# A change to a kernel

A Trainium2 kernel in raw Bass. Each change is traced through the code before it is run; then its result is given, and at the end why.

## The inputs

From the reference program:

~~~python
kernel_name = 'mk_decoder_preln_d2_seqx_r8_2d64e8'
~~~

The reference program's inputs, by name, type and shape:

~~~text
x: float32 [32, 64, 128]
ctx_512: float32 [32, 64, 64]
itok_BxS2xS_0_7: int32 [32, 64, 64]
L0_attn_wq: float32 [128, 128]
L0_attn_bq: float32 [128]
L0_attn_wk: float32 [128, 128]
L0_attn_bk: float32 [128]
L0_attn_wv: float32 [128, 128]
L0_attn_bv: float32 [128]
L0_attn_wo: float32 [128, 128]
L0_attn_bo: float32 [128]
L0_xattn_Wq: float32 [128, 1024]
L0_xattn_Wk: float32 [64, 1024]
L0_xattn_Wv: float32 [64, 1024]
L0_xattn_Wo: float32 [1024, 128]
L0_xattn_bo: float32 [128]
L0_ffn_W1: float32 [128, 32]
L0_ffn_b1: float32 [32]
L0_ffn_W2: float32 [32, 8]
L0_ffn_b2: float32 [8]
L0_ffn_Wa: float32 [8, 128, 512]
L0_ffn_Wb: float32 [8, 512, 128]
L1_attn_Wq: float32 [128, 128]
L1_attn_Wk: float32 [128, 128]
L1_attn_Wv: float32 [128, 128]
L1_attn_Wo: float32 [128, 128]
L1_attn_norm_w: float32 [16]
L1_xattn_proj_in: float32 [8, 256, 128]
L1_xattn_proj_out: float32 [8, 128, 256]
L1_ffn_Wr: float32 [128, 16]
L1_ffn_br: float32 [16]
L1_ffn_W1: float32 [16, 128, 512]
L1_ffn_W3: float32 [16, 128, 512]
L1_ffn_W2: float32 [16, 512, 128]
L1_ffn_gamma: float32 [16, 128]
L1_ffn_beta: float32 [16, 128]
~~~

## The kernel

This version passes the check below. Parts that the changes do not touch are left out, as marked.

~~~python
from contextlib import ExitStack
import numpy as np
import concourse.bass as bass
from concourse import mybir
from concourse.alu_op_type import AluOpType as ALU
ACT = mybir.ActivationFunctionType
AX = mybir.AxisListType
F32 = mybir.dt.float32
I32 = mybir.dt.int32
U32 = mybir.dt.uint32
B, S, D = 32, 64, 128
P = 128
T = B * S // P
EPS = 1e-5
H0, DH0 = 16, 8
HX, DX = 16, 64
CD = 64
JX = HX * CD // P
E0, F0, K0, R0 = 8, 512, 3, 32
H1, D1 = 8, 16
EX, FX = 8, 256
E1, F1, K1 = 16, 512, 2
SLOTS = (K1 * B * S + E1 * (P - 1)) // P + 1
CONST_WIDTHS = [P, P + H0, H1, P, P, E1, SLOTS]
G = 4
class Signal:
    def __init__(self, sem, base, per=1, unit=1, credit=0):
        self.sem, self.base, self.per, self.unit, self.credit = sem, base, per, unit, credit
        self.item, self.k = None, 0
    def did(self, instruction, n):
        self.item, self.k = n, self.k + 1 if n == self.item else 1
        assert self.k <= self.per
        instruction.then_inc(self.sem, self.unit)
        return self.at(n, self.k)
    def at(self, n, k=None):
        if n < -self.credit:
            return None
        return self, n, (self.per if k is None else k)
class Line(Signal):
    def __init__(self, sem, unit=1):
        super().__init__(sem, 0, 1, unit)
        self.count = 0
    def did(self, instruction):
        self.count += 1
        return super().did(instruction, Item(self.count - 1))
    def all(self):
        return self.at(Item(self.count - 1))
class Alternating:
    def __init__(self, even, odd):
        self.pair = even, odd
    def did(self, instruction, n):
        return self.pair[n.c % 2].did(instruction, n.half())
    def at(self, n):
        return self.pair[n.c % 2].at(n.half())
class Signals:
    def __init__(self, nc, ctx):
        self.nc, self.ctx, self.made, self.used = nc, ctx, {}, {}
    def new(self, count, per=1, unit=1, credit=0, queue="own"):
        kept = self.made.setdefault((unit, queue), [])
        k = self.used.setdefault((unit, queue), 0)
        if k == len(kept):
            kept.append([self.ctx.enter_context(self.nc.semaphore(f"{queue}_{unit}_{k}")), 0])
        self.used[(unit, queue)] = k + 1
        if credit:
            self.nc.vector.sem_inc(kept[k][0], credit * per * unit)
        base = kept[k][1] + credit * per * unit
        kept[k][1] = base + count * per * unit
        return Signal(kept[k][0], base, per, unit, credit)
    def alternating(self, count, per=1, queue="own"):
        return Alternating(self.new(-(-count // 2), per, 16, queue=queue), self.new(count // 2, per, 16, queue=queue))
    def recycle(self):
        self.used = {}
class Item:
    def __init__(self, c, i=None, scale=0):
        self.c, self.i, self.scale = c, i, scale
    def __sub__(self, d):
        return Item(self.c - d, self.i, self.scale)
    def __add__(self, d):
        return self - -d
    def half(self):
        return Item(self.c // 2, self.i, self.scale // 2)
    def __lt__(self, other):
        return self.c < other
    def __eq__(self, other):
        return other is not None and self.c == other.c and self.i is other.i
    def times(self, a, b=0):
        return self.c * a + b if self.i is None else self.i * (self.scale * a) + (self.c * a + b)
def after(engine, *marks):
    latest = {}
    for signal, n, k in filter(None, marks):
        reached = n.c * signal.per + k
        if signal not in latest or reached > latest[signal][0]:
            latest[signal] = reached, n
    for signal, (reached, n) in latest.items():
        u = signal.unit
        engine.wait_ge(signal.sem, n.times(signal.per * u, (reached - n.c * signal.per) * u + signal.base))
def pipeline(nc, count, steps, lead=0):
    depth = max(lag for lag, _ in steps)
    def at(m, parity, low=0, high=None):
        for lag, step in steps:
            if high is None or low <= m.c - lag < high:
                step(m - lag, (parity - lag) % 2)
    start = depth + 2
    passes = max(0, count - start) // 2
    for m in range(start):
        at(Item(m), m % 2, 0, count)
    if passes:
        with nc.Fori(0, passes) as i:
            for u in range(2):
                at(Item(start + u, i, 2), (start + u) % 2)
    for m in range(start + 2 * passes, count + depth):
        at(Item(m), m % 2, 0, count)
def build(nc, a, out, stages=6):
    a = dict(a)
    a["routes_w"] = nc.dram_tensor("routes_w", (B, E0), F32, kind="Internal").ap()
    for n in ("routed_rows", "expert_rows"):
        a[n] = nc.dram_tensor(n, (SLOTS * P, D), F32, kind="Internal").ap()
    ctx = ExitStack()
    with ctx:
        def sem(name):
            return ctx.enter_context(nc.semaphore(name))
        def sb(name, shape, dt=F32, at=None):
            return (at or ctx).enter_context(nc.sbuf_tensor(name, shape, dt))
        def twice(name, shape, dt=F32, at=None):
            return [sb(f"{name}{u}", shape, dt, at) for u in range(2)]
        PE, DVE, ACTE, POOL, SP = nc.tensor, nc.vector, nc.scalar, nc.gpsimd, nc.sync
        v = nc.vector
        signals = Signals(nc, ctx)
        new = signals.new
        bank = [ctx.enter_context(nc.psum_tensor(f"bank{k}", [P, 512], F32)) for k in range(8)]
        pe_line, dve_line, act_line, pool_line, sp_line = (Line(sem(f"{n}_line")) for n in ("pe", "dve", "act", "pool", "sp"))
        spare = sem("spare")
        def apart(engine, *marks):
            after(engine, *marks)
            engine.sem_inc(spare)
        def stage_end(keep=False):
            ends = [line.did(engine.drain()) for engine, line in
                    ((PE, pe_line), (DVE, dve_line), (ACTE, act_line), (POOL, pool_line))]
            for engine in (PE, DVE, ACTE, POOL, SP):
                after(engine, *ends)
            if not keep:
                signals.recycle()
        def chain(*instructions):
            for make in instructions:
                done = dve_line.did(make())
                after(DVE, done)
            return done
        def fill(dst, value):
            after(POOL, pool_line.all() if pool_line.count else None)
            return pool_line.did(nc.gpsimd.memset(dst, value))
        def loads(name):
            return Line(sem(name), 16)
        def load(line, dst, src, queue=SP):
            return line.did(queue.dma_start(dst, src))
        def row(src, parts=P):
            return src.rearrange("(o n) -> o n", o=1).to_broadcast([parts, src.shape[0]])
        X = sb("X", [P, T, D])
        HT = sb("HT", [P, T, P])
        consts = sb("consts", [P, a["consts"].shape[1]])
        at = iter(np.cumsum([0] + CONST_WIDTHS).tolist())
        ident, same_head0, head_of1, causal, before, ids, slot_start = (
            consts[:, c:c + w] for c, w in zip(at, CONST_WIDTHS))
        neghalf = sb("neghalf", [P, H1])
        h, hT = twice("h", [P, D]), twice("hT", [P, P])
        o_tok, oT = twice("o_tok", [P, D]), twice("oT", [P, P])
        stat, mv, ve, rstd = twice("stat", [P, 6]), twice("mv", [P, 2]), twice("ve", [P, 1]), twice("rstd", [P, 1])
        narrow_mem = sb("narrow_mem", [P, 2 * E0 * F0])
        wza = narrow_mem[:, 0:E0 * F0].rearrange("p (e f) -> p e f", e=E0)
        wzb = narrow_mem[:, E0 * F0:].rearrange("p (e c d) -> p e c d", e=E0, d=D)
        assert 2 * E0 * F0 == E1 * F1
        w2e = narrow_mem[:].rearrange("p (e d) -> p e d", d=D)
        w13 = sb("w13", [P, E1, 2 * F1])
        wpi, wpo = sb("wpi", [P, EX, FX]), sb("wpo", [P, EX, FX // P, D])
        rw1, rw2, rb1, rb2 = sb("rw1", [P, R0]), sb("rw2", [R0, E0]), sb("rb1", [R0, 1]), sb("rb2", [B, E0])
        wqk1, wv1, wo1, nw1 = sb("wqk1", [P, 2, D]), sb("wv1", [P, D]), sb("wo1", [P, D]), sb("nw1", [P, 1])
        wr, br = sb("wr", [P, E1]), sb("br", [P, E1])
        r_ld, a_ld, t_ld = loads("router_loaded"), loads("causal_weights_loaded"), loads("router1_loaded")
        first_ld, zones_ld, ens_ld = loads("first_loaded"), loads("zone_weights_loaded"), loads("ensemble_weights_loaded")
        experts_ld, narrow_ld = loads("expert_weights_loaded"), loads("expert_second_weights_loaded")
        out_st = loads("stored")
        x_view = a["x"].rearrange("b s d -> (b s) d").rearrange("(t p) d -> p t d", p=P)
        load(first_ld, X[:], x_view)
        load(first_ld, consts[:], a["consts"])
        neghalf_set = fill(neghalf[:], -0.5)
        class Norm:
            def __init__(self, turn_bank, keep=None, pool_step=None, count=T):
                self.bank, self.keep, self.pool_step = turn_bank, keep, pool_step
                self.stats, self.root, self.normed = new(count, 3), new(count), new(count)
                self.turned, self.moved = new(count), new(count)
                self.added = new(count) if pool_step else None
            def begin(self, n, u, *ready):
                after(DVE, *ready, self.normed.at(n - 2), self.stats.at(n - 2))
                x = X[:, n.times(1), :]
                apart(DVE, self.stats.did(v.bn_stats(stat[u][:], x), n))
                after(DVE, self.stats.did(v.bn_aggr(mv[u][:], stat[u][:]), n))
                after(DVE, self.root.at(n - 2))
                done = self.stats.did(v.tensor_scalar(ve[u][:], mv[u][:, 1:2], EPS, None, ALU.add), n)
                after(POOL, done, self.normed.at(n - 2))
                self.root.did(nc.gpsimd.tensor_tensor(rstd[u][:], ve[u][:], neghalf[:, 0:1], ALU.pow), n)
            def finish(self, n, u, *read):
                after(DVE, self.root.at(n), self.stats.at(n), self.turned.at(n - 2), self.added.at(n - 2) if self.added else None)
                x = X[:, n.times(1), :]
                normed = self.normed.did(v.tensor_scalar(h[u][:], x, mv[u][:, 0:1], rstd[u][:, 0:1],
                                                         ALU.subtract, ALU.mult), n)
                if self.added:
                    after(POOL, normed)
                    self.added.did(self.pool_step(n, u, x), n)
                after(PE, normed, self.moved.at(n - 1))
                turned = self.turned.did(nc.tensor.transpose(self.bank[:, 0:P], h[u][:], ident), n)
                after(ACTE, turned, *read)
                dst = hT[u][:] if self.keep is None else self.keep[:, n.times(1), :]
                self.moved.did(nc.scalar.activation(dst, self.bank[:, 0:P], ACT.Copy), n)
        w1 = ExitStack()
        wq0, wkv0, wo0 = sb("wq0", [P, D], at=w1), sb("wkv0", [P, 2 * D], at=w1), sb("wo0", [P, D], at=w1)
        bq0, bkv0, bo0 = sb("bq0", [P, 1], at=w1), sb("bkv0", [P, 2 * D], at=w1), sb("bo0", [P, D], at=w1)
        load(first_ld, wq0[:], a["L0_attn_wq"])
        load(first_ld, wkv0[:, 0:D], a["L0_attn_wk"])
        load(first_ld, wkv0[:, D:2 * D], a["L0_attn_wv"])
# ... lines 219 to 221 left out
        load(first_ld, bkv0[:, D:2 * D], row(a["L0_attn_bv"]), ACTE)
        load(first_ld, bo0[:], row(a["L0_attn_bo"]), ACTE)
        wqk = sb("wqk", [P, JX, P], at=w1)
        wvo = sb("wvo", [P, JX, D], at=w1)
        box = sb("box", [P, D], at=w1)
# ... lines 227 to 257 left out
        load(zones_ld, wza, a["L0_ffn_Wa"].rearrange("e d f -> d e f"))
        load(zones_ld, wzb.rearrange("p e c d -> p (e c) d"), a["L0_ffn_Wb"].rearrange("e (c p) d -> p (e c) d", p=P))
        load(ens_ld, wpi[:], a["proj_inT"])
        load(ens_ld, wpo[:].rearrange("p e c i -> p (e c) i"), a["proj_outT"].rearrange("e (c p) i -> p (e c) i", p=P))
        load(experts_ld, w13[:, :, 0:F1], a["L1_ffn_W1"].rearrange("e d f -> d e f"))
        load(experts_ld, w13[:, :, F1:], a["L1_ffn_W3"].rearrange("e d f -> d e f"))
        for u in range(2):
            fill(vones[u][:], 0.0)
            fill(vones[u][0:S, 0, D:], 1.0)
            fill(vones[u][S:P, 1, D:], 1.0)
        for engine in (PE, DVE, ACTE, POOL):
            after(engine, pool_line.all(), first_ld.all())
        norm = Norm(bank[0], pool_step=lambda n, u, x: nc.gpsimd.tensor_tensor(x, x, bo0[:], ALU.add))
        qkv_made, q_exp, k_exp = new(T, 2), new(T), new(T)
        kv_biased, q_mapped, k_mapped = new(T, 3), new(T, 2), new(T, 2)
        sums_made, sums_masked, applied, divided = new(T), new(T), new(T), new(T, 3)
        o_turned, o_moved, projected, streamed = new(T), new(T), new(T), new(T)
        def attn_project(n, u):
            after(PE, norm.moved.at(n), q_exp.at(n - 1), q_mapped.at(n - 1), kv_biased.at(n - 1))
            q = qkv_made.did(nc.tensor.matmul(bank[1][:, 0:P], wq0[:], hT[u][:], start=True, stop=True), n)
            kv = qkv_made.did(nc.tensor.matmul(bank[2][:, 0:2 * D], hT[u][:], wkv0[:], start=True, stop=True), n)
            after(ACTE, q, q_mapped.at(n - 2))
            q_e = q_exp.did(nc.scalar.activation(eq[u][:], bank[1][:, 0:P], ACT.Exp, bias=bq0[:, 0:1]), n)
            after(DVE, kv, k_mapped.at(n - 2), k_exp.at(n - 2), sums_made.at(n - 2))
            k_b = kv_biased.did(v.tensor_tensor(kb[u][:], bank[2][:, 0:D], bkv0[:, 0:D], ALU.add), n)
# ... lines 283 to 294 left out
        def attn_sums(n, u):
            after(PE, k_mapped.at(n), kv_biased.at(n), sums_masked.at(n - 1))
            m = sums_made.did(nc.tensor.matmul(bank[3][:, 0:2 * (D + H0)], kf[u][:], vones[u][:].rearrange("p a d -> p (a d)"),
                                               start=True, stop=True), n)
            after(DVE, m, applied.at(n - 2))
            sums_masked.did(v.tensor_tensor(
                kvsum[u][:], bank[3][:, 0:2 * (D + H0)].rearrange("p (a d) -> p a d", a=2),
                same_head0.unsqueeze(1).to_broadcast([P, 2, D + H0]), ALU.mult), n)
# ... lines 303 to 314 left out
        def attn_turn(n, u):
            after(PE, divided.at(n), o_moved.at(n - 1))
            m = o_turned.did(nc.tensor.transpose(bank[5][:, 0:P], o_tok[u][:], ident), n)
            after(ACTE, m, projected.at(n - 2))
            o_moved.did(nc.scalar.activation(oT[u][:], bank[5][:, 0:P], ACT.Copy), n)
        def attn_out(n, u):
            after(PE, o_moved.at(n), streamed.at(n - 1))
            m = projected.did(nc.tensor.matmul(bank[6][:, 0:P], oT[u][:], wo0[:], start=True, stop=True), n)
            after(DVE, m, norm.added.at(n))
            x = X[:, n.times(1), :]
            streamed.did(v.tensor_tensor(x, x, bank[6][:, 0:P], ALU.add), n)
# ... lines 326 to 343 left out
        if stages >= 2:
            w2 = ExitStack()
            qx = twice("qx", [P, JX, P], at=w2)
            pr = twice("pr", [P, HX, S], at=w2)
            prT = twice("prT", [P, JX, P], at=w2)
            ov = twice("ov", [P, JX, P], at=w2)
            ctxT = twice("ctxT", [P, 2, P], at=w2)
            ctxd = twice("ctxd", [P, 2, P], at=w2)
            top, tot = twice("top", [P, HX], at=w2), twice("tot", [P, HX], at=w2)
            for u in range(2):
                fill(ctxT[u][:], 0.0)
                fill(ctxd[u][:], 0.0)
            after(SP, pool_line.all())
            keys_in, vals_in = signals.alternating(T, 2, "keys"), signals.alternating(T, 2, "keys")
            norm = Norm(bank[6], pool_step=lambda n, u, x: nc.gpsimd.tensor_tensor(x, x, box[:], ALU.add))
            queried, q_moved = new(T, 2), new(T, 2)
            scored, shifted, raised = new(T, 2), new(T, 4), new(T, 2)
            summed, shared = new(T, 4), new(T, 2)
            p_turned, p_moved_act, p_moved_dve = new(T, 2), new(T), new(T)
            mixed, mix_moved_act, mix_moved_dve = new(T, 2), new(T), new(T)
            projected, streamed = new(T), new(T)
            def cross_load(n, u):
                after(SP, scored.at(n - 2))
                for g in range(2):
                    d = slice(g * S, (g + 1) * S)
                    keys_in.did(SP.dma_start(ctxT[u][d, :, d], a["ctxT"][bass.ds(n.times(2), 2)].rearrange("b c m -> c b m")), n)
                after(SP, mixed.at(n - 2))
                for g in range(2):
                    d = slice(g * S, (g + 1) * S)
                    vals_in.did(SP.dma_start(ctxd[u][d, :, d], a["ctx_512"][bass.ds(n.times(2), 2)].rearrange("b m c -> m b c")), n)
            def cross_query(n, u):
                after(PE, norm.moved.at(n), q_moved.at(n - 1))
                for k in range(2):
                    for j in range(4):
                        m = nc.tensor.matmul(bank[k][:, j * P:(j + 1) * P], wqk[:, 4 * k + j, :], hT[u][:], start=True, stop=True)
                    m = queried.did(m, n)
                    after(ACTE, m, scored.at(n - 2))
                    q_moved.did(nc.scalar.activation(qx[u][:, 4 * k:4 * k + 4, :], bank[k][:].rearrange("p (j n) -> p j n", j=4), ACT.Copy), n)
            def cross_score(n, u):
                after(PE, q_moved.at(n), keys_in.at(n), shifted.at(n - 1))
                for k in range(2):
# ... lines 385 to 395 left out
                    raised.did(nc.scalar.activation(pr[u][:, heads, :], pr[u][:, heads, :], ACT.Exp, scale=DX ** -0.5), n)
            def cross_share(n, u):
                for k in range(2):
                    heads = slice(8 * k, 8 * k + 8)
# ... lines 400 to 403 left out
                    shared.did(nc.gpsimd.tensor_tensor(pr[u][:, heads, :], pr[u][:, heads, :],
                                                       tot[u][:, heads].unsqueeze(2).to_broadcast([P, 8, S]), ALU.mult), n)
            def cross_turn(n, u):
                for k in range(2):
                    after(PE, shared.at(n, k + 1), mix_moved_act.at(n - 1), mix_moved_dve.at(n - 1))
# ... lines 409 to 417 left out
                    else:
                        after(DVE, m, mixed.at(n - 2))
                        p_moved_dve.did(v.tensor_copy(prT[u][:, 4:8, :], src), n)
            def cross_mix(n, u):
                after(PE, p_moved_act.at(n), p_moved_dve.at(n), vals_in.at(n))
                for b in range(2):
# ... lines 424 to 427 left out
                    if b == 0:
                        after(ACTE, m, projected.at(n - 2))
                        mix_moved_act.did(nc.scalar.activation(dst, src, ACT.Copy), n)
                    else:
                        after(DVE, m, projected.at(n - 2))
                        mix_moved_dve.did(v.tensor_copy(dst, src), n)
            def cross_out(n, u):
                after(PE, mix_moved_act.at(n), mix_moved_dve.at(n), streamed.at(n - 1))
                for j in range(JX):
                    m = nc.tensor.matmul(bank[7][:, 0:D], ov[u][:, j, :], wvo[:, j, :], start=(j == 0), stop=(j == JX - 1))
                after(DVE, projected.did(m, n), norm.added.at(n))
                x = X[:, n.times(1), :]
                streamed.did(v.tensor_tensor(x, x, bank[7][:, 0:D], ALU.add), n)
            pipeline(nc, T, [(0, cross_load), (0, norm.begin), (2, cross_share), (1, cross_query), (3, cross_out), (2, cross_turn),
                             (1, cross_score), (2, cross_mix), (0, lambda n, u: norm.finish(n, u, queried.at(n - 2)))])
            stage_end()
            w2.close()
        w1.close()
        def experts(count, chunks, w_up, w_down, hid, gate, gelu, beside=None):
            ups, outs = bank[0:4], bank[4:6]
            back = len(ups) // chunks
            total = T // G * count
            widened = new(total, chunks)
            by_act = new(total, chunks if gelu else chunks // 2, credit=back)
            by_dve = None if gelu else new(total, chunks // 2, credit=back)
            narrowed, streamed = new(total), new(total, G, credit=2)
            def widen(g, e, n):
                tokens = HT[:, bass.ds(g * G, G), :]
                for c in range(chunks):
                    up = ups[(e * chunks + c) % len(ups)]
                    act_reads = bool(gelu) or c % 2 == 0
                    after(PE, (by_act if act_reads else by_dve).at(n - back, c + 1 if gelu else None))
                    m = widened.did(nc.tensor.matmul(up[:], w_up[:, e, c * P:(c + 1) * P], tokens, start=True, stop=True), n)
                    dst = hid[e % 2][:, c, :]
                    if act_reads:
                        after(ACTE, m)
                        by_act.did(nc.scalar.activation(dst, up[:], gelu or ACT.Relu), n)
                    else:
                        after(DVE, m)
                        by_dve.did(v.tensor_scalar(dst, up[:], 0.0, None, ALU.max), n)
            def narrow(g, e, n):
                after(PE, by_act.at(n), None if gelu else by_dve.at(n), streamed.at(n - 2))
                o = outs[e % 2]
                for j in range(G):
                    for c in range(chunks):
                        m = nc.tensor.matmul(o[:, j * P:(j + 1) * P], hid[e % 2][:, c, j * P:(j + 1) * P], w_down[:, e, c, :],
                                             start=(c == 0), stop=(c == chunks - 1))
                after(DVE, narrowed.did(m, n), streamed.at(n - 1))
                for j in range(G):
                    x = X[:, g * G + j, :]
                    streamed.did(v.scalar_tensor_tensor(out=x, in0=o[:, j * P:(j + 1) * P], scalar=gate[:, g * G + j, e:e + 1],
                                                        in1=x, op0=ALU.mult, op1=ALU.add), n)
            with nc.Fori(0, T // G) as g:
                for e in range(count + 1):
                    if e < count:
                        widen(g, e, Item(e, g, count))
                    if e > 0:
                        narrow(g, e - 1, Item(e - 1, g, count))
                    if beside and e < count:
                        beside(g, e, Item(e, g, count))
# ... lines 488 to 492 left out
        gate = sb("gate", [P, T, EX], at=w5)
        load(g_ld, chosen[:], a["itok_tokens"].rearrange("(t p) k -> p t k", p=P))
        load(g_ld, weight[:], a["ctx_tokens"].rearrange("(t p) k -> p t k", p=P))
        if stages >= 3:
            w3 = ExitStack()
            sent, routes_ld = loads("routes_sent"), loads("routes_loaded")
            pooled = sb("pooled", [P, B], at=w3)
            rh, prob, one = sb("rh", [R0, B], at=w3), sb("prob", [B, E0], at=w3), sb("one", [B, 1], at=w3)
            best, best_atf = sb("best", [B, 8], at=w3), sb("best_atf", [B, 8], at=w3)
            best_at = sb("best_at", [B, 8], U32, at=w3)
            zone_b, picked0 = sb("zone_b", [B, E0], at=w3), sb("picked0", [B, E0], at=w3)
            zone_w = sb("zone_w", [P, T, E0], at=w3)
            ghid = twice("ghid", [P, F0 // P, G * P], at=w3)
            norm = Norm(bank[7], keep=HT, pool_step=lambda n, u, x: nc.gpsimd.tensor_tensor(x, x, h[u][:], ALU.add))
            summed = new(T)
            def pool_tokens(n, u):
                after(DVE, norm.moved.at(n))
                summed.did(v.tensor_reduce(pooled[:, bass.ds(n.times(2), 2)], HT[:, n.times(1), :].rearrange("p (b n) -> p b n", b=2),
                                           AX.X, ALU.add), n)
            pipeline(nc, T, [(0, norm.begin), (1, norm.finish), (2, pool_tokens)])
            stage_end()
            after(PE, r_ld.all())
            m = pe_line.did(nc.tensor.matmul(bank[0][0:R0, 0:B], rw1[:], pooled[:], start=True, stop=True))
            after(ACTE, m, r_ld.all())
            m = act_line.did(nc.scalar.activation(rh[:], bank[0][0:R0, 0:B], ACT.Tanh, bias=rb1[:, 0:1], scale=1.0 / S))
            after(PE, m)
            m = pe_line.did(nc.tensor.matmul(bank[1][0:B, 0:E0], rh[:], rw2[:], start=True, stop=True))
            after(DVE, m, r_ld.all())
            m = chain(lambda: v.tensor_tensor(prob[:], bank[1][0:B, 0:E0], rb2[:], ALU.add),
                      lambda: v.tensor_reduce(one[:], prob[:], AX.X, ALU.max),
                      lambda: v.tensor_scalar(prob[:], prob[:], one[:, 0:1], None, ALU.subtract))
            after(ACTE, m)
            after(DVE, act_line.did(nc.scalar.activation(prob[:], prob[:], ACT.Exp)))
            nc.scalar.preload_act_table(ACT.Gelu_apprx_tanh)
            chain(lambda: v.tensor_reduce(one[:], prob[:], AX.X, ALU.add),
                  lambda: v.reciprocal(one[:], one[:]),
                  lambda: v.tensor_scalar(prob[:], prob[:], one[:, 0:1], None, ALU.mult),
                  lambda: v.max(best[:], prob[:]),
                  lambda: v.max_index(best_at[:], best[:], prob[:]),
                  lambda: v.tensor_copy(best_atf[:], best_at[:]),
                  lambda: v.tensor_reduce(one[:], best[:, 0:K0], AX.X, ALU.add),
                  lambda: v.reciprocal(one[:], one[:]),
                  lambda: v.tensor_scalar(best[:], best[:], one[:, 0:1], None, ALU.mult))
            for k in range(K0):
# ... lines 537 to 539 left out
                if k > 0:
                    m = chain(lambda: v.tensor_tensor(zone_b[:], zone_b[:], picked0[:], ALU.add))
            after(SP, m)
            load(sent, a["routes_w"], zone_b[:])
            after(SP, sent.all())
            for g in range(2):
                load(routes_ld, zone_w[g * S:(g + 1) * S, :, :],
                     a["routes_w"].rearrange("(o t g) k -> g o t k", o=1, g=2)[g].to_broadcast([S, T, E0]))
        if stages >= 3:
            after(DVE, g_ld.all())
            for engine in (PE, DVE):
                after(engine, routes_ld.all(), zones_ld.all())
            assert E0 == EX
            gates = new(T // G * E0, 2, credit=1)
            def make_gate(g, e, n):
                tiles = bass.ds(g * G, G)
                after(DVE, gates.at(n - 1))
                after(DVE, gates.did(v.scalar_tensor_tensor(out=picked[:], in0=chosen[:, tiles, :], scalar=float(e),
                                                            in1=weight[:, tiles, :], op0=ALU.is_equal, op1=ALU.mult), n))
                gates.did(v.tensor_reduce(gate[:, tiles, e:e + 1], picked[:], AX.X, ALU.add), n)
            experts(E0, F0 // P, wza, wzb, ghid, zone_w, ACT.Gelu_apprx_tanh, make_gate)
            stage_end()
            load(narrow_ld, w2e, a["L1_ffn_W2"].rearrange("e (c p) d -> p (e c) d", p=P))
        if stages >= 4:
# ... lines 564 to 566 left out
            sm = twice("sm", [P, H1, P], at=w4)
            v1, o17 = twice("v1_", [P, H1, D1 + 1], at=w4), twice("o17_", [P, H1, D1 + 1], at=w4)
            dn, sq, on = twice("dn", [P, H1], at=w4), twice("sq", [P, H1, D1], at=w4), twice("on", [P, H1, D1], at=w4)
            for u in range(2):
                fill(v1[u][:], 1.0)
            after(DVE, a_ld.all())
            m = chain(lambda: v.tensor_scalar(wo1[:], wo1[:], nw1[:, 0:1], None, ALU.mult))
            for engine in (PE, ACTE, DVE):
                after(engine, a_ld.all(), pool_line.all(), m)
            W17 = H1 * (D1 + 1)
            PER_BANK = 3
            norm = Norm(bank[0])
            qkv_made, qkv_moved, spread = new(T), new(T, 3), new(T)
            scored, masked = new(T, 2), new(T, 2)
            mixed, taken = new(T), new(T, H1)
            divided, rooted, normed = new(T, 6), new(T), new(T)
            o_turned, o_moved, projected, streamed = new(T), new(T), new(T), new(T)
            def causal_project(n, u):
                after(PE, norm.moved.at(n), qkv_moved.at(n - 1))
                nc.tensor.matmul(bank[1][:, 0:P], wqk1[:, 0, :], hT[u][:], start=True, stop=True)
                nc.tensor.matmul(bank[1][:, P:2 * P], wqk1[:, 1, :], hT[u][:], start=True, stop=True)
                m = qkv_made.did(nc.tensor.matmul(bank[1][:, 2 * P:3 * P], hT[u][:], wv1[:], start=True, stop=True), n)
                after(ACTE, m, spread.at(n - 2), scored.at(n - 2), mixed.at(n - 2))
                q = qkv_moved.did(nc.scalar.activation(qT[u][:], bank[1][:, 0:P], ACT.Copy), n)
# ... lines 591 to 594 left out
                spread.did(nc.gpsimd.tensor_tensor(qh[u][:], qT[u][:].unsqueeze(1).to_broadcast([P, H1, P]),
                                                   head_of1.unsqueeze(2).to_broadcast([P, H1, P]), ALU.mult), n)
            def causal_score(n, u):
                after(PE, spread.at(n), qkv_moved.at(n), masked.at(n - 1))
                for k in range(2):
                    m = scored.did(nc.tensor.matmul(bank[2 + k][:], kT[u][:], qh[u][:, 4 * k:4 * k + 4, :].rearrange("p h n -> p (h n)"),
                                                    start=True, stop=True), n)
                    after(DVE, m, mixed.at(n - 2))
                    masked.did(v.tensor_tensor(sm[u][:, 4 * k:4 * k + 4, :], bank[2 + k][:].rearrange("p (h n) -> p h n", h=4),
                                               causal.unsqueeze(1).to_broadcast([P, 4, P]), ALU.mult), n)
            def causal_mix(n, u):
# ... lines 606 to 611 left out
                for hd, (bk, r) in enumerate(places):
                    c = r * W17 + hd * (D1 + 1)
                    taken.did(v.tensor_copy(o17[u][:, hd, :], bk[:, c:c + D1 + 1]), n)
            def causal_divide(n, u):
                row_sum = o17[u][:, :, D1]
                wide_dn = dn[u][:].unsqueeze(2).to_broadcast([P, H1, D1])
                after(DVE, taken.at(n), normed.at(n - 2), o_turned.at(n - 2))
                for make in (
# ... lines 620 to 626 left out
                    after(DVE, m)
            def causal_root(n, u):
                after(DVE, divided.at(n))
                m = rooted_in.did(v.tensor_scalar(dn[u][:], dn[u][:], 1.0 / D1, EPS, ALU.mult, ALU.add), n)
                after(POOL, m)
                rooted.did(nc.gpsimd.tensor_tensor(dn[u][:], dn[u][:], neghalf[:, 0:H1], ALU.pow), n)
            rooted_in = new(T)
            def causal_turn(n, u):
                after(DVE, rooted.at(n))
                m = normed.did(v.tensor_tensor(on[u][:], on[u][:], dn[u][:].unsqueeze(2).to_broadcast([P, H1, D1]), ALU.mult), n)
                after(PE, m, streamed.at(n - 1))
                m = o_turned.did(nc.tensor.transpose(bank[7][:, 0:P], on[u][:].rearrange("p h d -> p (h d)"), ident), n)
                after(ACTE, m, projected.at(n - 2))
                o_moved.did(nc.scalar.activation(oT[u][:], bank[7][:, 0:P], ACT.Copy), n)
            def causal_out(n, u):
                after(PE, o_moved.at(n))
                m = projected.did(nc.tensor.matmul(bank[7][:, P:2 * P], oT[u][:], wo1[:], start=True, stop=True), n)
                after(DVE, m)
                x = X[:, n.times(1), :]
                streamed.did(v.tensor_tensor(x, x, bank[7][:, P:2 * P], ALU.add), n)
            pipeline(nc, T, [(0, norm.begin), (3, causal_turn), (1, causal_project), (2, causal_mix),
                             (0, lambda n, u: norm.finish(n, u, qkv_made.at(n - 2))),
                             (2, causal_divide), (2, causal_root), (1, causal_score), (3, causal_out)])
            stage_end()
            w4.close()
        if stages >= 5:
            norm = Norm(bank[7], keep=HT)
            pipeline(nc, T, [(0, norm.begin), (1, norm.finish)])
            stage_end()
            after(PE, ens_ld.all())
            nc.scalar.preload_act_table(ACT.Relu)
            experts(EX, FX // P, wpi, wpo, [t[:, 0:FX // P, :] for t in ghid], gate, None)
            stage_end()
            w3.close()
            w5.close()
        if stages >= 6:
            w6 = ExitStack()
            zero = sb("zero", [P, D], at=w6)
            sent_rows = signals.alternating(T + 2, K1, "rows")
            lg, eqs = sb("lg", [P, T, E1], at=w6), sb("eqs", [P, T, E1], at=w6)
            first, second = sb("first", [P, T, E1], at=w6), sb("second", [P, T, E1], at=w6)
            m1, m2, rk = sb("m1", [P, T], at=w6), sb("m2", [P, T], at=w6), sb("rk", [P, T], at=w6)
            rid = sb("rid", [P, E1], at=w6)
            Hn = HT
            after(POOL, fill(zero[:], 0.0))
            rows_p = a["routed_rows"].rearrange("(j p) d -> p j d", p=P)
            for u in range(2):
                for k in range(K1):
                    part = slice((2 * u + k) * SLOTS // 4, (2 * u + k + 1) * SLOTS // 4)
                    zeroed = sent_rows.did(nc.gpsimd.dma_start(rows_p[:, part, :], zero[:].unsqueeze(1).to_broadcast([P, SLOTS // 4, D])),
                                           Item(u))
            norm = Norm(bank[7], pool_step=lambda n, u, x: nc.gpsimd.tensor_copy(Hn[:, n.times(1), :], h[u][:]))
            scored, kept = new(T), new(T)
            after(PE, t_ld.all())
            def score(n, u):
                after(PE, norm.moved.at(n), kept.at(n - 1))
                m = scored.did(nc.tensor.matmul(bank[6][:, 0:E1], hT[u][:], wr[:], start=True, stop=True), n)
                after(ACTE, m)
                kept.did(nc.scalar.activation(lg[:, n.times(1), :], bank[6][:, 0:E1], ACT.Copy), n)
            pipeline(nc, T, [(0, norm.begin), (1, lambda n, u: norm.finish(n, u, scored.at(n - 2))), (1, score)])
            for engine in (POOL, SP):
                after(engine, sent_rows.at(Item(0)), sent_rows.at(Item(1)))
            stage_end(keep=True)
            after(DVE, t_ld.all())
# ... lines 691 to 766 left out
            def dispatch(n, u):
                for engine in (DVE, ACTE):
                    after(engine, sent_rows.at(n))
                m1_ = placed.did(v.tensor_copy(row_at[u][:], where[:, n.times(1), :]), n)
                m2_ = copied.did(nc.scalar.activation(sent_row[u][:], Hn[:, n.times(1), :], ACT.Copy), n)
                apart(POOL, m1_, m2_)
                for k in range(K1):
                    sent_rows.did(nc.gpsimd.indirect_dma_start(
                        a["routed_rows"], bass.IndirectOffsetOnAxis(ap=row_at[u][:, k:k + 1], axis=0), sent_row[u][:], None), n + 2)
            pipeline(nc, T, [(0, dispatch)])
            for engine in (POOL, SP):
                after(engine, sent_rows.at(Item(T)), sent_rows.at(Item(T + 1)))
            stage_end()
            xg, yn = twice("xg", [P, D], at=w6), twice("yn", [P, D], at=w6)
            gb = twice("gb", [P, 2 * D], at=w6)
            silu = twice("silu", [P, F1], at=w6)
            prodT = twice("prodT", [P, F1 // P, P], at=w6)
            rows_in, affine_in, y_out = (signals.alternating(SLOTS, queue="slots") for _ in range(3))
            x_turned, x_moved = new(SLOTS), new(SLOTS)
            widened, gated, product = new(SLOTS, 2), new(SLOTS), new(SLOTS)
            p_turned, p_moved, narrowed = new(SLOTS), new(SLOTS), new(SLOTS)
            measured, rooted, normed, scaled = new(SLOTS, 3), new(SLOTS), new(SLOTS), new(SLOTS, 2)
            after(PE, experts_ld.all(), narrow_ld.all())
            def expert_of(engine, n):
                return engine.value_load(slot_e[0:1, bass.ds(n.times(1), 1)], min_val=0, max_val=E1 - 1)
            def slot_load(n, u):
                after(SP, x_turned.at(n - 2))
                rows_in.did(SP.dma_start(xg[u][:], a["routed_rows"][bass.ds(n.times(P), P), :]), n)
            def slot_affine(n, u):
                e = expert_of(SP, n)
                after(SP, scaled.at(n - 2))
                affine_in.did(SP.dma_start(gb[u][:], a["gamma_beta"][bass.ds(e, 1), :].to_broadcast([P, 2 * D])), n)
            def slot_turn(n, u):
                after(PE, rows_in.at(n), x_moved.at(n - 1))
                m = x_turned.did(nc.tensor.transpose(bank[7][:, 0:P], xg[u][:], ident), n)
                after(ACTE, m, widened.at(n - 2))
                x_moved.did(nc.scalar.activation(hT[u][:], bank[7][:, 0:P], ACT.Copy), n)
# ... lines 804 to 813 left out
            def slot_turn_hidden(n, u):
                after(PE, product.at(n), p_moved.at(n - 1))
                for c in range(F1 // P):
                    m = nc.tensor.transpose(bank[4][:, c * P:(c + 1) * P], silu[u][:, c * P:(c + 1) * P], ident)
                after(ACTE, p_turned.did(m, n), narrowed.at(n - 2))
                p_moved.did(nc.scalar.activation(prodT[u][:], bank[4][:].rearrange("p (c n) -> p c n", c=F1 // P), ACT.Copy), n)
# ... lines 820 to 831 left out
            def slot_finish(n, u):
                after(DVE, rooted.at(n), y_out.at(n - 2))
                m = normed.did(v.tensor_scalar(yn[u][:], bank[5 + u][:, 0:D], mv[u][:, 0:1], rstd[u][:, 0:1],
                                               ALU.subtract, ALU.mult), n)
                after(POOL, m, affine_in.at(n))
                after(POOL, scaled.did(nc.gpsimd.tensor_tensor(yn[u][:], yn[u][:], gb[u][:, 0:D], ALU.mult), n))
                scaled.did(nc.gpsimd.tensor_tensor(yn[u][:], yn[u][:], gb[u][:, D:2 * D], ALU.add), n)
            def slot_store(n, u):
                after(SP, scaled.at(n))
                y_out.did(SP.dma_start(a["expert_rows"][bass.ds(n.times(P), P), :], yn[u][:]), n)
# ... lines 842 to 852 left out
            def fetch(n, u):
                after(DVE, got_rows.at(n - 2))
                m = placed.did(v.tensor_copy(row_at[u][:], where[:, n.times(1), :]), n)
                apart(POOL, m, taken.at(n - 2))
                for k in range(K1):
                    got_rows.did(nc.gpsimd.indirect_dma_start(
                        got[k][u][:], None, a["expert_rows"], bass.IndirectOffsetOnAxis(ap=row_at[u][:, k:k + 1], axis=0)), n)
# ... lines 860 to 879 left out
def constants():
    r, c = np.arange(P)[:, None], np.arange(P)[None, :]
    masks = [r == c, np.concatenate([r // DH0 == c // DH0, r // DH0 == c[:, :H0]], axis=1), r // D1 == c[:, :H1],
             (r // S == c // S) & (c >= r), r < c,
             c[:, :E1] + 0 * r, P * c[:, :SLOTS] + 0 * r]
    return np.concatenate([m.astype(np.float32) for m in masks], axis=1)
# ... lines 886 to 899 left out
def kernel(**inputs):
# ... lines 901 to 904 left out
    args = {n: nc.dram_tensor(f"in_{n}", v.shape, mybir.dt.from_np(v.dtype), kind="ExternalInput").ap()
            for n, v in arrays.items()}
    build(nc, args, nc.dram_tensor("out_x", (B, S, D), F32, kind="ExternalOutput").ap())
# ... lines 908 to 910 left out
~~~

## The check

Each version is built for the chip and then run in the instruction-level simulator with its race detector on. The run must end, and the outputs must be finite and agree with the reference within bounds. A version can fail by a data race, a semaphore race, a deadlock, NaN or inf, wrong values, a read of memory that it has not written, or a refusal by the build. The simulator fills memory that was never written with NaN and refuses most reads of bytes that still belong to an earlier tile. The race detector takes semaphore waits and drains, with what follows from them, as order. Queue order serves between TensorE's matmuls and transposes, except in the row-tile case below; on another engine it does not order a compute instruction's write after an earlier compute instruction's read, whatever the distance. It also counts as data races, when nothing orders them, two engines on one PSUM bank and 32-partition quadrant, reads included; two matmuls from different row tiles of one tiling mode into one bank and quadrant; and two Pool instructions in which different Q7 cores both read or both write the same 16 partitions, the cores being counted from each operand's start partition. A wait on an engine's compute instruction covers its earlier compute instructions. Most reads of SBUF or PSUM bytes last written under another tensor's name are refused, padding included.

## Change 1, to the kernel above

~~~diff
--- before.py
+++ after.py
@@ -77,6 +77,8 @@
         return Item(self.c - d, self.i, self.scale)
     def __add__(self, d):
         return self - -d
+    def upto(self, last):
+        return self if self.i is not None else Item(min(self.c, last))
     def half(self):
         return Item(self.c // 2, self.i, self.scale // 2)
     def __lt__(self, other):
@@ -161,9 +163,12 @@
         ident, same_head0, head_of1, causal, before, ids, slot_start = (
             consts[:, c:c + w] for c, w in zip(at, CONST_WIDTHS))
         neghalf = sb("neghalf", [P, H1])
-        h, hT = twice("h", [P, D]), twice("hT", [P, P])
+        hT = twice("hT", [P, P])
         o_tok, oT = twice("o_tok", [P, D]), twice("oT", [P, P])
-        stat, mv, ve, rstd = twice("stat", [P, 6]), twice("mv", [P, 2]), twice("ve", [P, 1]), twice("rstd", [P, 1])
+        norm_sets = [tuple(twice(f"{name}_{k}_", [P, w]) for name, w in (("h", D), ("stat", 6), ("mv", 2), ("ve", 1), ("rstd", 1)))
+                     for k in range(2)]
+        pooled = sb("pooled", [P, B])
+        lg = sb("lg", [P, T, E1])
         narrow_mem = sb("narrow_mem", [P, 2 * E0 * F0])
         wza = narrow_mem[:, 0:E0 * F0].rearrange("p (e f) -> p e f", e=E0)
         wzb = narrow_mem[:, E0 * F0:].rearrange("p (e c d) -> p e c d", e=E0, d=D)
@@ -183,33 +188,34 @@
         load(first_ld, consts[:], a["consts"])
         neghalf_set = fill(neghalf[:], -0.5)
         class Norm:
-            def __init__(self, turn_bank, keep=None, pool_step=None, count=T):
-                self.bank, self.keep, self.pool_step = turn_bank, keep, pool_step
-                self.stats, self.root, self.normed = new(count, 3), new(count), new(count)
-                self.turned, self.moved = new(count), new(count)
-                self.added = new(count) if pool_step else None
+            def __init__(self, turn_bank, keep=None, pool_step=None, count=T, buffers=0, sharing=None, credit=0):
+                self.turn, self.keep, self.pool_step, self.sharing = turn_bank, keep, pool_step, sharing or (lambda n: None)
+                self.h, self.stat, self.mv, self.ve, self.rstd = norm_sets[buffers]
+                self.stats, self.root, self.normed = new(count, 3, credit=credit), new(count, credit=credit), new(count, credit=credit)
+                self.turned, self.moved = new(count, credit=credit), new(count, credit=credit)
+                self.added = new(count, credit=credit) if pool_step else None
             def begin(self, n, u, *ready):
                 after(DVE, *ready, self.normed.at(n - 2), self.stats.at(n - 2))
-                x = X[:, n.times(1), :]
-                apart(DVE, self.stats.did(v.bn_stats(stat[u][:], x), n))
-                after(DVE, self.stats.did(v.bn_aggr(mv[u][:], stat[u][:]), n))
+                x, stat, mv, ve = X[:, n.times(1), :], self.stat[u], self.mv[u], self.ve[u]
+                apart(DVE, self.stats.did(v.bn_stats(stat[:], x), n))
+                after(DVE, self.stats.did(v.bn_aggr(mv[:], stat[:]), n))
                 after(DVE, self.root.at(n - 2))
-                done = self.stats.did(v.tensor_scalar(ve[u][:], mv[u][:, 1:2], EPS, None, ALU.add), n)
+                done = self.stats.did(v.tensor_scalar(ve[:], mv[:, 1:2], EPS, None, ALU.add), n)
                 after(POOL, done, self.normed.at(n - 2))
-                self.root.did(nc.gpsimd.tensor_tensor(rstd[u][:], ve[u][:], neghalf[:, 0:1], ALU.pow), n)
+                self.root.did(nc.gpsimd.tensor_tensor(self.rstd[u][:], ve[:], neghalf[:, 0:1], ALU.pow), n)
             def finish(self, n, u, *read):
                 after(DVE, self.root.at(n), self.stats.at(n), self.turned.at(n - 2), self.added.at(n - 2) if self.added else None)
-                x = X[:, n.times(1), :]
-                normed = self.normed.did(v.tensor_scalar(h[u][:], x, mv[u][:, 0:1], rstd[u][:, 0:1],
+                x, h = X[:, n.times(1), :], self.h[u]
+                normed = self.normed.did(v.tensor_scalar(h[:], x, self.mv[u][:, 0:1], self.rstd[u][:, 0:1],
                                                          ALU.subtract, ALU.mult), n)
                 if self.added:
                     after(POOL, normed)
-                    self.added.did(self.pool_step(n, u, x), n)
-                after(PE, normed, self.moved.at(n - 1))
-                turned = self.turned.did(nc.tensor.transpose(self.bank[:, 0:P], h[u][:], ident), n)
+                    self.added.did(self.pool_step(n, u, x, h[:]), n)
+                after(PE, normed, self.moved.at(n - 1), self.sharing(n))
+                turned = self.turned.did(nc.tensor.transpose(self.turn, h[:], ident), n)
                 after(ACTE, turned, *read)
                 dst = hT[u][:] if self.keep is None else self.keep[:, n.times(1), :]
-                self.moved.did(nc.scalar.activation(dst, self.bank[:, 0:P], ACT.Copy), n)
+                self.moved.did(nc.scalar.activation(dst, self.turn, ACT.Copy), n)
         w1 = ExitStack()
         wq0, wkv0, wo0 = sb("wq0", [P, D], at=w1), sb("wkv0", [P, 2 * D], at=w1), sb("wo0", [P, D], at=w1)
         bq0, bkv0, bo0 = sb("bq0", [P, 1], at=w1), sb("bkv0", [P, 2 * D], at=w1), sb("bo0", [P, D], at=w1)
@@ -267,7 +273,7 @@
             fill(vones[u][S:P, 1, D:], 1.0)
         for engine in (PE, DVE, ACTE, POOL):
             after(engine, pool_line.all(), first_ld.all())
-        norm = Norm(bank[0], pool_step=lambda n, u, x: nc.gpsimd.tensor_tensor(x, x, bo0[:], ALU.add))
+        norm = Norm(bank[0][:, 0:P], pool_step=lambda n, u, x, h: nc.gpsimd.tensor_tensor(x, x, bo0[:], ALU.add))
         qkv_made, q_exp, k_exp = new(T, 2), new(T), new(T)
         kv_biased, q_mapped, k_mapped = new(T, 3), new(T, 2), new(T, 2)
         sums_made, sums_masked, applied, divided = new(T), new(T), new(T), new(T, 3)
@@ -355,7 +361,12 @@
                 fill(ctxd[u][:], 0.0)
             after(SP, pool_line.all())
             keys_in, vals_in = signals.alternating(T, 2, "keys"), signals.alternating(T, 2, "keys")
-            norm = Norm(bank[6], pool_step=lambda n, u, x: nc.gpsimd.tensor_tensor(x, x, box[:], ALU.add))
+            norm = Norm(bank[6][:, 0:P], pool_step=lambda n, u, x, h: nc.gpsimd.tensor_tensor(x, x, box[:], ALU.add),
+                        sharing=lambda n: zone_norm.moved.at(n - ZONE_LAG))
+            zone_norm = Norm(bank[6][:, P:2 * P], keep=HT, buffers=1, sharing=lambda n: norm.moved.at((n + (ZONE_LAG - 1)).upto(T - 1)),
+                             pool_step=lambda n, u, x, h: nc.gpsimd.tensor_tensor(x, x, h, ALU.add))
+            ZONE_LAG = 5
+            summed_tokens = new(T)
             queried, q_moved = new(T, 2), new(T, 2)
             scored, shifted, raised = new(T, 2), new(T, 4), new(T, 2)
             summed, shared = new(T, 4), new(T, 2)
@@ -438,8 +449,14 @@
                 after(DVE, projected.did(m, n), norm.added.at(n))
                 x = X[:, n.times(1), :]
                 streamed.did(v.tensor_tensor(x, x, bank[7][:, 0:D], ALU.add), n)
-            pipeline(nc, T, [(0, cross_load), (0, norm.begin), (2, cross_share), (1, cross_query), (3, cross_out), (2, cross_turn),
-                             (1, cross_score), (2, cross_mix), (0, lambda n, u: norm.finish(n, u, queried.at(n - 2)))])
+            def zone_sum(n, u):
+                after(DVE, zone_norm.moved.at(n))
+                summed_tokens.did(v.tensor_reduce(pooled[:, bass.ds(n.times(2), 2)],
+                                                  HT[:, n.times(1), :].rearrange("p (b n) -> p b n", b=2), AX.X, ALU.add), n)
+            pipeline(nc, T, [(0, cross_load), (0, norm.begin), (4, lambda n, u: zone_norm.begin(n, u, streamed.at(n))),
+                             (6, zone_sum), (2, cross_share), (1, cross_query), (3, cross_out), (2, cross_turn),
+                             (1, cross_score), (ZONE_LAG, zone_norm.finish), (2, cross_mix),
+                             (0, lambda n, u: norm.finish(n, u, queried.at(n - 2)))])
             stage_end()
             w2.close()
         w1.close()
@@ -496,29 +513,20 @@
         if stages >= 3:
             w3 = ExitStack()
             sent, routes_ld = loads("routes_sent"), loads("routes_loaded")
-            pooled = sb("pooled", [P, B], at=w3)
             rh, prob, one = sb("rh", [R0, B], at=w3), sb("prob", [B, E0], at=w3), sb("one", [B, 1], at=w3)
             best, best_atf = sb("best", [B, 8], at=w3), sb("best_atf", [B, 8], at=w3)
             best_at = sb("best_at", [B, 8], U32, at=w3)
             zone_b, picked0 = sb("zone_b", [B, E0], at=w3), sb("picked0", [B, E0], at=w3)
             zone_w = sb("zone_w", [P, T, E0], at=w3)
             ghid = twice("ghid", [P, F0 // P, G * P], at=w3)
-            norm = Norm(bank[7], keep=HT, pool_step=lambda n, u, x: nc.gpsimd.tensor_tensor(x, x, h[u][:], ALU.add))
-            summed = new(T)
-            def pool_tokens(n, u):
-                after(DVE, norm.moved.at(n))
-                summed.did(v.tensor_reduce(pooled[:, bass.ds(n.times(2), 2)], HT[:, n.times(1), :].rearrange("p (b n) -> p b n", b=2),
-                                           AX.X, ALU.add), n)
-            pipeline(nc, T, [(0, norm.begin), (1, norm.finish), (2, pool_tokens)])
-            stage_end()
             after(PE, r_ld.all())
-            m = pe_line.did(nc.tensor.matmul(bank[0][0:R0, 0:B], rw1[:], pooled[:], start=True, stop=True))
+            m = pe_line.did(nc.tensor.matmul(bank[6][0:R0, 0:B], rw1[:], pooled[:], start=True, stop=True))
             after(ACTE, m, r_ld.all())
-            m = act_line.did(nc.scalar.activation(rh[:], bank[0][0:R0, 0:B], ACT.Tanh, bias=rb1[:, 0:1], scale=1.0 / S))
+            m = act_line.did(nc.scalar.activation(rh[:], bank[6][0:R0, 0:B], ACT.Tanh, bias=rb1[:, 0:1], scale=1.0 / S))
             after(PE, m)
-            m = pe_line.did(nc.tensor.matmul(bank[1][0:B, 0:E0], rh[:], rw2[:], start=True, stop=True))
+            m = pe_line.did(nc.tensor.matmul(bank[7][0:B, 0:E0], rh[:], rw2[:], start=True, stop=True))
             after(DVE, m, r_ld.all())
-            m = chain(lambda: v.tensor_tensor(prob[:], bank[1][0:B, 0:E0], rb2[:], ALU.add),
+            m = chain(lambda: v.tensor_tensor(prob[:], bank[7][0:B, 0:E0], rb2[:], ALU.add),
                       lambda: v.tensor_reduce(one[:], prob[:], AX.X, ALU.max),
                       lambda: v.tensor_scalar(prob[:], prob[:], one[:, 0:1], None, ALU.subtract))
             after(ACTE, m)
@@ -547,8 +555,8 @@
                      a["routes_w"].rearrange("(o t g) k -> g o t k", o=1, g=2)[g].to_broadcast([S, T, E0]))
         if stages >= 3:
             after(DVE, g_ld.all())
-            for engine in (PE, DVE):
-                after(engine, routes_ld.all(), zones_ld.all())
+            after(PE, zones_ld.all())
+            after(DVE, routes_ld.all())
             assert E0 == EX
             gates = new(T // G * E0, 2, credit=1)
             def make_gate(g, e, n):
@@ -575,7 +583,9 @@
                 after(engine, a_ld.all(), pool_line.all(), m)
             W17 = H1 * (D1 + 1)
             PER_BANK = 3
-            norm = Norm(bank[0])
+            norm = Norm(bank[0][:, 0:P], sharing=lambda n: ens_norm.moved.at(n - ENS_LAG))
+            ens_norm = Norm(bank[0][:, P:2 * P], keep=HT, buffers=1, sharing=lambda n: norm.moved.at((n + (ENS_LAG - 1)).upto(T - 1)))
+            ENS_LAG = 5
             qkv_made, qkv_moved, spread = new(T), new(T, 3), new(T)
             scored, masked = new(T, 2), new(T, 2)
             mixed, taken = new(T), new(T, H1)
@@ -646,13 +656,11 @@
                 streamed.did(v.tensor_tensor(x, x, bank[7][:, P:2 * P], ALU.add), n)
             pipeline(nc, T, [(0, norm.begin), (3, causal_turn), (1, causal_project), (2, causal_mix),
                              (0, lambda n, u: norm.finish(n, u, qkv_made.at(n - 2))),
-                             (2, causal_divide), (2, causal_root), (1, causal_score), (3, causal_out)])
+                             (2, causal_divide), (2, causal_root), (1, causal_score), (3, causal_out),
+                             (4, lambda n, u: ens_norm.begin(n, u, streamed.at(n))), (ENS_LAG, ens_norm.finish)])
             stage_end()
             w4.close()
         if stages >= 5:
-            norm = Norm(bank[7], keep=HT)
-            pipeline(nc, T, [(0, norm.begin), (1, norm.finish)])
-            stage_end()
             after(PE, ens_ld.all())
             nc.scalar.preload_act_table(ACT.Relu)
             experts(EX, FX // P, wpi, wpo, [t[:, 0:FX // P, :] for t in ghid], gate, None)
@@ -663,7 +671,7 @@
             w6 = ExitStack()
             zero = sb("zero", [P, D], at=w6)
             sent_rows = signals.alternating(T + 2, K1, "rows")
-            lg, eqs = sb("lg", [P, T, E1], at=w6), sb("eqs", [P, T, E1], at=w6)
+            eqs = sb("eqs", [P, T, E1], at=w6)
             first, second = sb("first", [P, T, E1], at=w6), sb("second", [P, T, E1], at=w6)
             m1, m2, rk = sb("m1", [P, T], at=w6), sb("m2", [P, T], at=w6), sb("rk", [P, T], at=w6)
             rid = sb("rid", [P, E1], at=w6)
@@ -675,7 +683,7 @@
                     part = slice((2 * u + k) * SLOTS // 4, (2 * u + k + 1) * SLOTS // 4)
                     zeroed = sent_rows.did(nc.gpsimd.dma_start(rows_p[:, part, :], zero[:].unsqueeze(1).to_broadcast([P, SLOTS // 4, D])),
                                            Item(u))
-            norm = Norm(bank[7], pool_step=lambda n, u, x: nc.gpsimd.tensor_copy(Hn[:, n.times(1), :], h[u][:]))
+            norm = Norm(bank[7][:, 0:P], pool_step=lambda n, u, x, h: nc.gpsimd.tensor_copy(Hn[:, n.times(1), :], h))
             scored, kept = new(T), new(T)
             after(PE, t_ld.all())
             def score(n, u):
@@ -777,6 +785,7 @@
             for engine in (POOL, SP):
                 after(engine, sent_rows.at(Item(T)), sent_rows.at(Item(T + 1)))
             stage_end()
+            _, stat, mv, ve, rstd = norm_sets[0]
             xg, yn = twice("xg", [P, D], at=w6), twice("yn", [P, D], at=w6)
             gb = twice("gb", [P, 2 * D], at=w6)
             silu = twice("silu", [P, F1], at=w6)
~~~

### Trace

1. Hunks in order.
 - `Item.upto`: clamps a static item index.
 - Buffers: `h, stat, mv, ve, rstd` become two sets in `norm_sets`; `pooled` and `lg` become permanent.
 - `Norm`: takes a PSUM slice, a buffer set, a `sharing` mark and a credit; `pool_step` takes `h`.
 - Stage 1: call adapted, bank 0 columns 0:P.
 - Stage 2: `zone_norm` on bank 6 columns P:2P, keeps HT, adds h to X on Pool; `zone_sum` writes `pooled`; the step list grows.
 - Stage 3: norm pipeline and its `stage_end` go; router uses banks 6 and 7; PE no longer waits for `routes_ld`.
 - Stage 4: `ens_norm` on bank 0 columns P:2P, keeps HT; two steps are appended.
 - Stage 5: norm pipeline and `stage_end` go.
 - Stage 6: `lg` moved out, lambda adapted, names unpacked from `norm_sets[0]`.

2. Helpers. `upto` returns self for loop items and `Item(min(self.c, last))` for static ones. In stage 2 the depth is 6, so start = 8, passes = (16-8)//2 = 4, the loop covers m = 8..15 and the epilogue 16..21. A zone item n = m-5 asks for `norm.moved` at n+4 = m-1. Inside the loop that is at most 14, so no clamp is needed. At m = 16..20 it is 15..19, clamped to 15, which exists.

3. Buffers. Growth is the second set (1024+48+16+8+8 bytes) plus 128 bytes for `pooled`; `lg` only moves. That is small. Set 1 is written by `bn_stats`, `bn_aggr`, `tensor_scalar` and the Pool pow before each read. `pooled` columns 2n, 2n+1 for n = 0..15 fill all 32 before the router matmul. No unwritten read appears.

4. Stage 2, X. Does `zone_norm.begin(m-4)` read X too early? It waits `streamed.at(n)`, issued by `cross_out` (lag 3) in iteration m-1. The Pool step `x + h` follows `after(POOL, normed)`, and a wait on that DVE instruction covers the earlier `bn_stats` read. The h buffer is rewritten only after `self.turned.at(n - 2)` and `self.added.at(n - 2)`. Operands are SBUF, so Pool is legal. Closed.

5. Stage 2, bank 6. Can PE write one half while ACT reads the other? The Trainium skill's PSUM page makes the hazard one of bank × quadrant, so disjoint columns do not help. List order in iteration m: `zone_norm.finish` (item m-5) stands before `norm.finish` (item m). The zone transpose waits `norm.moved` of m-1, the latest norm turn. The norm transpose waits `zone_norm.moved.at(n - ZONE_LAG)`, item m-5, issued just before it. At m = 5: zone 0 waits norm.moved 4; norm 5 waits zone.moved 0, already queued on PE and ACT. At m = 10: zone 5 waits norm 9; norm 10 waits zone 5. At m = 20: zone 15 waits norm 15. Each of these waits names the other norm's latest turn and points backwards in issue, so there is neither collision nor cycle.

6. `zone_sum(m-6)` waits `zone_norm.moved` of m-6, issued in iteration m-1. It reads the HT slice that ACT wrote. No other printed stage 2 step touches HT. The hidden setup lines and the partly hidden `cross_score`, `cross_share`, `cross_turn` and `cross_mix` are not judged.

7. Stage 3. The removed `stage_end` was preceded by stage 2's own, which drains PE, DVE, ACT and Pool and recycles the signals, so `pooled`, HT and X are settled. PE may run past the routes load. Its expert matmuls write `bank[0:4]` and `bank[4:6]`, while the router's ACT and DVE reads use 6 and 7. PE reads `wza` and `wzb` after `zones_ld.all()`, and only DVE reads `zone_w`, after `routes_ld.all()`. The `by_act` credits come from a DVE `sem_inc` placed after that wait, so PE's first widen waits for them anyway. No race.

8. Stage 4, bank 0. The list is norm.begin (0), turn (3), project (1), mix (2), `norm.finish` (0), divide (2), root (2), score (1), out (3), ens begin (4), `(ENS_LAG, ens_norm.finish)`. Here the second norm's finish is last, after `norm.finish`, the reverse of stage 2. Yet the marks have the same form: `sharing=lambda n: ens_norm.moved.at(n - ENS_LAG)` with ENS_LAG = 5.
 - Depth 5 gives start = 7, so m = 0..6 are static.
 - m = 0..4: n-5 is negative, `at` returns None, no wait.
 - m = 5: `norm.finish(5)` puts on PE `after(PE, normed, self.moved.at(n - 1), self.sharing(n))`. The last mark is `ens_norm.moved` item 0, a `wait_ge` for base+1. The ens `moved` signal has credit 0 and is not yet incremented.

9. Who raises `ens_norm.moved` to base+1? Only `self.moved.did(nc.scalar.activation(dst, self.turn, ACT.Copy), n)` in `ens_norm.finish(0)`. That runs on ACT after `after(ACTE, turned, *read)`, and `turned` is the PE transpose of ens item 0. `pipeline` calls steps in list order, so iteration 5 emits `ens_norm.finish(0)` after `norm.finish(5)`. The transpose therefore sits on PE behind the wait. Could PE pass the wait? The Trainium skill's TensorE page allows only LDWEIGHTS to be pulled ahead, with MATMULs in program order, and a transpose is a MATMUL. The wait is also an instruction of its own in the PE stream. PE waits for ACT, ACT for the transpose, the transpose for PE.

10. Could the semaphore already stand above base? `Signals.new` sets base to the total of all earlier users, and each printed user increments exactly its count. Stage 3's `stage_end` closed them. So the value is exactly base, and the cycle cannot be escaped by old counts or by timing.

11. Remaining places. The opposite mark, `norm.moved.at(n+4)`, for ens item m-5 names m-1, although norm item m has already been issued, so it would also leave the norm 5 read by ACT unordered with the ens 0 transpose. That is never reached, because PE stops first. HT is free in stage 4 after stage 3's `stage_end`. Stage 5's experts follow stage 4's `stage_end`. In stage 6 `lg` is written by ACT before use, and the unpacked names match set 0, which the stage 6 norm uses.

12. Weighing. Stages 1 to 3 show no fault in the printed lines. In stage 4, at m = 5, PE waits for a count that depends on a later instruction of its own queue, on every schedule. The mis-set reverse mark ranks second, as it lies behind the stop. The forecast is a deadlock in the stage 4 pipeline.

Verdict before the run: it deadlocks (chance of passing: 3 in 100).

### Result

The version deadlocked.

~~~text
DeadlockException: Deadlock detected!
simulate(): machine quiescent with 8 timeline(s) still parked — deadlock:
  Core 0: PE waits for PL, PL waits for PE.
  The program has branches, so an instruction said to be still to come may never run.
  Core 0: PE is stuck at I-4410 (Matmult, kernel.py:215): own_1_9 (Sem125) is 64 and must be >= 65. PL I-6986 (TensorTensor, kernel.py:840) would add 1, but comes 136 instructions after I-4456, where PL is stuck; 23 more instructions would add to it.
  Core 0: PL is stuck at I-4456 (TensorTensor, kernel.py:205): own_1_5 (Sem121) is 35 and must be >= 38. PE I-6894 (Matmult, kernel.py:826) would add 1, but comes 341 instructions after I-4410, where PE is stuck; 42 more instructions would add to it.
  Core 0: DVE is stuck at I-4438 (EventSemaphore, just before kernel.py:613): own_1_13 (Sem129) is 56 and must be >= 57. PE I-4436 (Matmult, kernel.py:610) would add 1, but comes 2 instructions after I-4410, where PE is stuck; 11 more instructions would add to it.
  Core 0: SP is stuck at I-5559 (EventSemaphore): pe_line (Sem100) is 7 and must be >= 8. PE I-5537 (Drain, just after kernel.py:215) would add 1, but comes 166 instructions after I-4410, where PE is stuck; 6 more instructions would add to it.
  Core 0: ACT is stuck at I-4412 (EventSemaphore, just before kernel.py:218): own_1_3 (Sem119) is 69 and must be >= 70. PE I-4410 (Matmult, kernel.py:215) would add 1, but PE is stuck at it; 28 more instructions would add to it.
~~~

## Trying a fix

Steps 8 and 9 found it: PE at I-4410 (line 215) needs own_1_9, `ens_norm.moved`, at 65 and sees 64; ACT at I-4412 needs own_1_3, `turned`, at 70 from that transpose. The repair must emit `ens_norm.finish` before `norm.finish`, as stage 2 does, which suits both marks.

~~~diff
--- before.py
+++ after.py
@@ -656,7 +656,7 @@
                 streamed.did(v.tensor_tensor(x, x, bank[7][:, P:2 * P], ALU.add), n)
             pipeline(nc, T, [(0, norm.begin), (3, causal_turn), (1, causal_project), (2, causal_mix),
-                             (0, lambda n, u: norm.finish(n, u, qkv_made.at(n - 2))),
+                             (ENS_LAG, ens_norm.finish), (0, lambda n, u: norm.finish(n, u, qkv_made.at(n - 2))),
                              (2, causal_divide), (2, causal_root), (1, causal_score), (3, causal_out),
-                             (4, lambda n, u: ens_norm.begin(n, u, streamed.at(n))), (ENS_LAG, ens_norm.finish)])
+                             (4, lambda n, u: ens_norm.begin(n, u, streamed.at(n)))])
             stage_end()
             w4.close()
~~~

In iteration m the ens transpose of m-5 now waits for `norm.moved` of m-1, and the norm transpose of m for `ens_norm.moved` of m-5, just emitted; both marks point backwards and alternate the two engines on bank 0. `ens_norm.begin` of m-5 still precedes, in iteration m-1. Counts and space stay the same. The remaining risk is a fault in stages 5 or 6, or in left-out lines, that the deadlock hid; it looks small. Chance of passing: 92 in 100.

The patched version passed the check.

The run confirms that the one pipeline of stage 4, which holds both norms, ends and that the patched version has no fault left that the check finds; the patched version was not run on a chip. The patch cures the fault by changing only the emission order, and gives up no part of the change. Keeping the list and moving both marks, to `n - (ENS_LAG + 1)` and `n + ENS_LAG`, would be another repair, so the steps did not have to be reordered; that was not tried.

## Why change 1 failed

The code decides: `pipeline` emits steps in list order, so a PE wait must name a count whose producer does not depend on an instruction that stands behind the wait on PE. Here the producer is an ACT copy, and it depends on the ens transpose behind the wait. By the Trainium skill's TensorE page only LDWEIGHTS is pulled ahead. Before the change, the second norm had its own pipeline after stage 4's `stage_end`, and `finish` had no `sharing` mark. A chip would hang too (not run).

The trace in hindsight. The forecast of a deadlock was right; steps 8 and 9 decided it, and the message bears out step 10: the count stood exactly at base. The PL instruction that the message names for own_1_9 belongs to stage 6, where `new` hands the same semaphore to `rooted`; the producer awaited in stage 4 is the ACT copy of step 9.

Two side claims are false. Step 9 says that the wait is an instruction of its own in the PE stream, but the message shows PE stuck at the Matmult itself, so the transpose of norm item 5 carries the wait. The cycle is the same, as the ens transpose still stands behind it on PE. Step 3 says that `lg` only moves, but as a permanent buffer it takes 1024 bytes per partition in stages 1 to 5 as well, where it was not held before. Nothing failed by that.

Step 11's second fault, the ACT read of norm item 5 left unordered with the transpose of ens item 0, was not reached. In the patched version `ens_norm.finish` comes first, so its wait for `norm.moved` of m-1 names the latest norm turn, and that fault is absent. The patched version keeps the stage 2 changes and passed, so step 5's ordering of bank 6 held. The hidden lines set aside in step 6 did not stop the run.

To carry over. When two pipelined steps wait for each other's marks at fixed lags, over a PSUM bank or any other shared buffer, check from the first m where both run that whatever the awaited count needs from the waiting engine's own in-order queue is emitted before the wait.
